# A change to a kernel

A Trainium2 kernel in raw Bass. Each change is traced through the code before it is run; then its result is given, and at the end why.

## The inputs

From the reference program:

~~~python
kernel_name = 'mk_conv_seq_d4_conv_nchw512_r2_e73aa4'
~~~

The reference program's inputs, by name, type and shape:

~~~text
x: float32 [4, 256, 32, 32]
L0_conv_Wq: float32 [32, 256]
L0_conv_bq: float32 [32]
L0_conv_Wk: float32 [32, 256]
L0_conv_bk: float32 [32]
L0_conv_Wv: float32 [256, 256]
L0_conv_bv: float32 [256]
L0_conv_gamma: float32 []
L0_conv_bn_w: float32 [256]
L0_conv_bn_b: float32 [256]
L1_conv_gamma: float32 [256]
L1_conv_beta: float32 [256]
L1_conv_qkv_w: float32 [768, 256]
L1_conv_qkv_b: float32 [768]
L1_conv_proj_w: float32 [256, 256]
L1_conv_proj_b: float32 [256]
L2_conv_gn_w: float32 [256]
L2_conv_gn_b: float32 [256]
L2_conv_qkv_w: float32 [768, 256]
L2_conv_qkv_b: float32 [768]
L2_conv_proj_w: float32 [256, 256]
L2_conv_proj_b: float32 [256]
L3_conv_norm_scale: float32 [256]
L3_conv_norm_bias: float32 [256]
L3_conv_qkv_w: float32 [768, 256]
L3_conv_qkv_b: float32 [768]
L3_conv_proj_w: float32 [256, 256]
L3_conv_proj_b: float32 [256]
~~~

## The kernel

This version passes the check below. Parts that the changes do not touch are left out, as marked.

~~~python
from contextlib import ExitStack
import concourse.bass as bass
from concourse import mybir
ALU = mybir.AluOpType
ACT = mybir.ActivationFunctionType
AX = mybir.AxisListType
F32 = mybir.dt.float32
F32R = mybir.dt.float32r
BF16 = mybir.dt.bfloat16
B, C, N = 4, 256, 1024
PART = 128
CT = C // PART
NT = N // PART
HALF = N // 2
HEADS, CH = 8, 32
QUADH = 4
GROUPS = HEADS // QUADH
K0 = C // 8
STACK = 3 * CH
EPS = 1e-5
STEPS = 2 * NT * QUADH
# ... lines 22 to 30 left out
def attention_stack(nc, x, w0, w1, w2, w3, wp1, wp2, wp3, par_d, ident_d, gmat_d, out):
    with ExitStack() as ctx:
        def sb(name, shape, dt=F32, scope=ctx):
            return scope.enter_context(nc.sbuf_tensor(name, shape, dt))
        def sem(name):
            return ctx.enter_context(nc.semaphore(name))
        X = sb("X", [PART, B, CT, N])
        XH = sb("XH", [PART, CT, N], F32R)
# ... lines 39 to 41 left out
        BST = sb("BST", [PART, CT, 2, 6])
        GST = sb("GST", [PART, CT, 2])
        SC = sb("SC", [PART, CT, 2])
        PAR = sb("PAR", [PART, NPAR])
        ident = sb("identity", [PART, PART])
        gmat = sb("group_mean", [PART, PART])
# ... lines 48 to 51 left out
        MV = sb("MV", [PART, CT, 2])
        TMP = sb("TMP", [PART, CT])
        BNS = sb("BNS", [PART, CT, B * 2, 6])
        psD = ctx.enter_context(nc.psum_tensor("psD", [PART, 2, N], F32))
        psA = ctx.enter_context(nc.psum_tensor("psA", [PART, 2, HALF], F32))
        psO = ctx.enter_context(nc.psum_tensor("psO", [PART, 2, HALF], F32))
# ... lines 58 to 60 left out
        out_v = out.rearrange("b (t p) n -> p b t n", p=PART)
        w_dram = [w.rearrange("(t p) n -> p t n", p=PART) for w in (w0, w1, w2, w3)]
        wp_dram = [None] + [w.rearrange("(t p) n -> p t n", p=PART) for w in (wp1, wp2, wp3)]
        x_loaded = [sem(f"x_loaded_{b}") for b in range(B)]
        w_loaded = [sem(f"w_loaded_{layer}") for layer in range(3)]
        wp_loaded = [None] + [sem(f"wp_loaded_{layer}") for layer in (1, 2, 3)]
        mean_done, stat_done, factors_done = sem("means_done_23"), sem("stat_done_23"), sem("factors_done_23")
# ... lines 68 to 74 left out
        def wait(e, s, value):
            if not isinstance(value, int) or value > 0:
                e.wait_ge(s, value)
        def norm_statistics(e, xb):
            for t in range(CT):
                for h in range(2):
                    e.bn_stats(BST[:, t, h, :], xb[:, t, h * HALF:(h + 1) * HALF])
            e.drain()
            for t in range(CT):
                last = e.bn_aggr(MV[:, t, :], BST[:, t, :, :].rearrange("p a b -> p (a b)"))
            return last
        def squares(e, norm):
            e.wait_ge(mean_done, norm + 1)
            e.tensor_tensor(TMP[:, :], MV[:, :, 0], MV[:, :, 0], ALU.mult)
            e.tensor_copy(GST[:, :, 0], MV[:, :, 0])
            e.drain()
            e.tensor_tensor(GST[:, :, 1], TMP[:, :], MV[:, :, 1], ALU.add).then_inc(stat_done, 1)
# ... lines 92 to 105 left out
        def single_heads():
            with ExitStack() as stage:
# ... lines 108 to 114 left out
                PR = sb("P", [PART, 2, N], F32, stage)
# ... lines 116 to 130 left out
                SCB = sb("SCB", [PART, CT, B, 2], F32, stage)
# ... lines 132 to 141 left out
                def one_head(layer):
# ... lines 143 to 153 left out
                    xn_done, xh_done, xl_done = sem("xn_done" + n), sem("xh_done" + n), sem("xl_done" + n)
# ... lines 155 to 184 left out
                    with nc.Block() as block:
# ... lines 186 to 388 left out
                            def input_low(b):
                                for t in range(CT):
                                    e.wait_ge(xh_done, CT * b + t + 1)
                                    if L1:
                                        e.wait_ge(xn_done, CT * b + t + 1)
                                    src = XN[:, t * N:(t + 1) * N] if L1 else X[:, b, t, :]
                                    e.tensor_tensor(XL[:, t, :], src, XH[:, t, :].bitcast(F32), ALU.subtract).then_inc(xl_done, 1)
# ... lines 396 to 509 left out
                        def _(e):
                            def input_high(b):
                                for t in range(CT):
                                    if b and t == 0:
                                        e.wait_ge(unit_full, index["v", 1, b - 1] + 1)
                                    if L1:
                                        e.wait_ge(bn_done, CT * b + t + 1)
                                        e.activation(XH[:, t, :], X[:, b, t, :], ACT.Identity, scale=SCB[:, t, b, 0:1],
                                                     bias=SCB[:, t, b, 1:2]).then_inc(xh_done, 1)
                                    else:
                                        e.wait_ge(x_loaded[b], 16)
                                        e.activation(XH[:, t, :], X[:, b, t, :], ACT.Copy).then_inc(xh_done, 1)
                            def next_input():
                                e.wait_ge(factors_done, 1)
                                e.wait_ge(unit_full, index["v", 1, B - 1] + 1)
                                for t in range(CT):
                                    e.activation(XH[:, t, :], X[:, 0, t, :], ACT.Identity, scale=SC[:, t, 0:1],
                                                 bias=SC[:, t, 1:2]).then_inc(xh8_done, 1)
                                    e.activation(X[:, 0, t, :], X[:, 0, t, :], ACT.Identity, scale=SC[:, t, 0:1],
                                                 bias=SC[:, t, 1:2]).then_inc(xn8_done, 1)
                            def high(i, b):
                                u = ("k", i, b)
                                e.wait_ge(unit_full, index[u] + 1)
                                p = PART if L1 else 2 * K0
                                if not L1:
                                    wait(e, stacked, 16 * STACK_DMAS * b)
                                hi = k_terms(i)[0] if L1 else KL[0:p, 0, :]
                                bias = par("bqk1", 4)[:, i:i + 1] if L1 else par("bqk0", 1, p)
                                e.activation(hi, psD[0:p, index[u] % 2, :], ACT.Identity, bias=bias).then_inc(unit_high, 1)
                            def values_high(i, b):
                                u = ("v", i, b)
                                e.wait_ge(unit_full, index[u] + 1)
                                tiles = slice(i * (NT // 2), (i + 1) * (NT // 2))
                                e.activation(VH[:, tiles, :].rearrange("p t c -> p (t c)"), psD[:, index[u] % 2, :],
                                             ACT.Copy).then_inc(unit_high, 1)
                            def exponent(i, b):
                                g = NT * b + i
                                e.wait_ge(max_done, g + 1)
                                wait(e, t_full, g - 1)
# ... lines 549 to 556 left out
                            def attended_high(b, h, c):
                                e.wait_ge(av_full, CT * (2 * b + h) + c + 1)
                                if (b or h) and c == 0:
                                    e.wait_ge(unit_full, index["p", 1 - h, b - 1 + h] + 1)
                                e.activation(AH[:, c, :], psO[:, c, :], ACT.Identity,
                                             bias=par("bv1", 2)[:, c:c + 1]).then_inc(a_high, 1)
# ... lines 563 to 598 left out
                        def _(e):
                            def input_low(b):
                                for t in range(CT):
                                    e.wait_ge(xh_done, CT * b + t + 1)
                                    e.wait_ge(xn_done, CT * b + t + 1)
                                    e.tensor_tensor(XL[:, t, :], XN[:, t * N:(t + 1) * N], XH[:, t, :].bitcast(F32),
                                                    ALU.subtract).then_inc(xl_done, 1)
# ... lines 606 to 610 left out
                            def norm(i, b):
# ... lines 612 to 615 left out
                            def eight_head_weights(part):
                                if part == 0:
                                    e.wait_ge(w_loaded[2], 16)
                                    e.wait_ge(unit_full, index["v", 1, B - 1] + 1)
# ... lines 620 to 629 left out
                            def next_weights(part):
                                if part == 0:
                                    e.wait_ge(w_loaded[1], 16)
                                    e.wait_ge(unit_full, index["v", 1, B - 1] + 1)
# ... lines 634 to 640 left out
                                else:
                                    e.wait_ge(wp_loaded[1], 16)
# ... lines 643 to 678 left out
                        def _(e):
# ... lines 680 to 684 left out
                            e.dma_start(X[:, 0], x_v[:, 0]).then_inc(x_loaded[0], 16)
                            for tile, d in ((PAR, par_d), (ident, ident_d), (gmat, gmat_d)):
                                e.dma_start(tile[:, :], d).then_inc(s_const, 16)
                            for b in range(1, B):
                                e.dma_start(X[:, b], x_v[:, b]).then_inc(x_loaded[b], 16)
                            e.wait_ge(w_low[0], 1)
                            e.dma_start(raw(1), w_dram[1]).then_inc(w_loaded[1], 16)
                            e.dma_start(raw_wp1, wp_dram[1]).then_inc(wp_loaded[1], 16)
                            for b in range(B):
                                e.wait_ge(unit_low, lows["k", 0, b])
                                if b >= 2:
                                    e.wait_ge(unit_full, index["s", NT - 1, b - 2] + 1)
                                for dst, src in stack_copies(b % 2):
                                    e.dma_start(dst, src).then_inc(stacked, 16)
                            e.wait_ge(stacked, 16 * STACK_DMAS * B)
                def stack_copies(slot):
                    k, q = slice(0, K0), slice(K0, 2 * K0)
                    for row, part in ((0, KL), (1, QL), (2, KL)):
                        yield KH[row * K0:(row + 1) * K0, slot, :].bitcast(F32), part[k, 0, :].bitcast(F32)
                    for row, part in ((0, KL), (1, KL), (2, QL)):
                        yield QH[row * K0:(row + 1) * K0, slot, :].bitcast(F32), part[q, 0, :].bitcast(F32)
                one_head(0)
# ... lines 707 to 738 stand in the diff
            return psD[:, i // 2, i % 2 * HALF:(i % 2 + 1) * HALF]
        def score_bank(s, p):
            i = (s + p) % SCORE_BANKS
# ... lines 742 to 770 stand in the diff
                phase(r * 2 + 2, 0, r * 2 + 3, 1, 3, r, odd, proj=proj, norm=r + 2, norm_b=norm_b)
            two, three = (2, 2, 2, 2), (3, 3, 3, 3)
            phase(None, None, 0, 0, 0, None, two, norm=0, norm_b=0)
            phase(0, 0, 1, 1, 1, None, two, norm=1, norm_b=1)
            with e.Fori(0, B - 2) as r:
                two_phases(r, two, two, r, r + 2)
            two_phases(B - 2, two, (2, 3, 3, 2), B - 2, 0)
            two_phases(B - 1, three, (3, 3, 3, 2), B - 1, 1)
            with e.Fori(B, ROUNDS - 1) as r:
                two_phases(r, three, three, r - B, (r + 2) % B)
            phase(NGRP - 1, 1, None, None, 4, None, three)
        def eight_heads():
            with ExitStack() as stage:
                eight_heads_in(stage)
        def eight_heads_in(stage):
# ... lines 786 to 792 stand in the diff
            A = sb("A", [PART, CT, N], F32, stage)
            WP = sb("WP", [PART, CT, C], F32, stage)
            VT = sb("VT", [PART, N], F32, stage)
# ... lines 796 to 802 stand in the diff
            scale = CH ** -0.5
            n = "_23"
            w3_staged = SH[:, :, :].rearrange("p t n -> p (t n)")[:, 0:CT * 3 * C].rearrange("p (t n) -> p t n", t=CT)
            w3_loaded, w3_high, w3_split = sem("w3_loaded"), sem("w3_high"), sem("w3_split")
            d_full = sem("unit_full" + n)
            vec_free, act_free = sem("unit_taken_by_vector" + n), sem("unit_taken_by_scalar" + n)
            st_full, exp_done = sem("scores_full" + n), sem("exp_done" + n)
            av_done, sum_done, out_done = sem("av_done" + n), sem("sum_done" + n), sem("out_done" + n)
            xn_done, xh_done, xl_done, ones_set = xn8_done, xh8_done, xl8_done, sem("ones_row_set" + n)
            high_done, low_done, row_dma = sem("qk_high" + n), sem("qk_low" + n), sem("max_row_filled" + n)
            stack_dma = [sem(f"stack_filled{n}_head{q}") for q in range(QUADH)]
            s_out = sem("stored" + n)
            def stacks_filled(e, G, heads=range(QUADH)):
                for q in heads:
                    wait(e, stack_dma[q], (G + 1) * STACK_DMAS * 16)
            def units_full(G, u):
                names = [x[0] for x in UNITS[2 + G % 2]]
                return base_of("all", 2 + G % 2, G // 2 - 1) + len(names) - names[::-1].index(u)
            with nc.Block() as block:
                @block.tensor
                def _(e):
                    def weigh(P, p, h, j):
                        if j == 0:
                            wait(e, out_done, 2 * P + h)
                        wait(e, exp_done, STEPS * P + QUADH * (NT * h + j + 1))
                        source = PR[:, j % 4, :].rearrange("p (q n) -> p q n", q=QUADH)
                        for q in range(QUADH):
                            cols = slice(CH * q, CH * q + CH)
                            mm = e.matmul(psO[cols, 0, :], V[:, p, j, cols], source[:, q, :], start=(j == 0), stop=(j == NT - 1))
                        if j < NT - DIRECT:
                            mm.then_inc(av_done, 1)
                    def sums(full, P, h):
                        for j in (NT - 1, NT - 2, NT):
                            if j == NT:
                                wait(e, sum_done, ADDS * (2 * P + h + 1))
                            source = PA[:, :] if j == NT else PR[:, j % 4, :]
                            source = source.rearrange("p (q n) -> p q n", q=QUADH)
                            for q in range(QUADH):
                                mm = e.matmul(full[CH * q:CH * q + CH, :], ones[:, 0:CH], source[:, q, :],
                                              start=(j == NT - 1), stop=(j == NT))
                            if j == NT - 2:
                                mm.then_inc(av_done, 1)
                        return mm
                    def all_taken(place, r, k):
                        engine = "scalar" if k > 0 and UNITS[place][k - 1][0] in "vwkqKQ" else "vector"
                        count = min(k, 0) + taken(UNITS[place], max(k, 0), engine)
                        wait(e, act_free if engine == "scalar" else vec_free, base_of(engine, place, r) + count)
                    def project(out_ap, column, h):
                        mv = slice(h * HALF, (h + 1) * HALF)
                        return split_products(e, out_ap, [(w[:, t, column:column + PART], xx[:, t, mv])
                                                          for w, xx in ((WH, XH), (WL, XH), (WH, XL)) for t in range(CT)])
                    def output(out_ap, i, group_halves, layer):
                        o, mv = slice(i // 2 * PART, (i // 2 + 1) * PART), slice(i % 2 * HALF, (i % 2 + 1) * HALF)
# ... lines 856 to 870 stand in the diff
                                wait(e, xl_done, group - gg + CT)
                                if layers[1] == 3:
                                    e.wait_ge(w3_split, 1)
                            mm = project(full, 2 * PART * gg + PART * (u in "qQ"), i)
                        elif u == "z":
                            mm = sums(full, P - i, i)
                        elif u == "v":
                            mm = project(full, 2 * C + PART * g, i)
                        elif u == "w":
                            halves_v = [j for j, (name, _, _) in enumerate(UNITS[place]) if name == "v"]
                            all_taken(place, r, halves_v[i] + 1)
# ... lines 882 to 917 stand in the diff
                            for j, at in WEIGH:
                                if at + HALF_STEPS - STEPS == s and not (isinstance(P, int) and P == 0):
                                    weigh(P - 1, 1 - p, 1, j)
                                for h in range(2):
                                    if at + HALF_STEPS * h == s:
                                        weigh(P, p, h, j)
                    def tail():
# ... lines 925 to 935 stand in the diff
                def _(e):
                    def take_half(full, p, h):
                        out_ap = A[:, p, h * HALF:(h + 1) * HALF]
                        e.transpose(ST[:, :], full).then_inc(vec_free, 1)
                        e.drain()
                        e.reciprocal(RT[:, :], ST[:, 0:HALF:CH])
                        e.drain()
                        e.transpose(out_ap, RT[:, :].unsqueeze(2).broadcast_to([PART, HALF // CH, CH]))
                        e.drain()
                        e.tensor_tensor(out_ap, psO[:, 0, :], out_ap, ALU.mult).then_inc(out_done, 1)
                    def add_residual(i, b, full, layer):
                        c = i // 2
# ... lines 948 to 972 stand in the diff
                    def phase(P, p, G, g, place, r, layers, proj=None, norm=None, norm_b=None):
# ... lines 974 to 1008 stand in the diff
                            e.wait_ge(d_full, units_full(NGRP // 2 - 1, "v"))
                            e.activation(WH[:, :, :], w3_staged, ACT.Copy).then_inc(w3_high, 1)
                            return
                        u, _, i = UNITS[place][k]
                        group, gg = (G + 1, 1 - g) if u in "KQ" else (G, g)
                        which, mv = int(u in "qQ"), slice(i * HALF, (i + 1) * HALF)
                        if what == "high":
                            e.drain()
                            e.activation(SH[:, which, :].bitcast(F32R), SL[:, which, :], ACT.Copy).then_inc(high_done, 1)
                            return
                        full = bank(place, k)
                        e.wait_ge(d_full, base_of("all", place, r) + k + 1)
                        if u == "w":
                            wait(e, av_done, (G - 1) * 2 * PIECES)
                            e.activation(V[:, g, i * NT // 2:(i + 1) * NT // 2, :].rearrange("p t c -> p (t c)"), full,
                                         ACT.Copy).then_inc(act_free, 1)
                        else:
                            if u == "K" and i == 0:
                                stacks_filled(e, G)
                            bias = (par(f"bv{layers[0]}", 2)[:, g:g + 1] if u == "v"
                                    else par(f"bqk{layers[1]}", 4)[:, 2 * gg + which:2 * gg + which + 1])
                            e.activation(VT[:, mv] if u == "v" else SL[:, which, mv], full, ACT.Identity,
                                         bias=bias).then_inc(act_free, 1)
                    def phase(P, p, G, g, place, r, layers, proj=None, norm=None, norm_b=None):
                        events = []
                        for k, (u, at, i) in enumerate(UNITS[place]):
                            if u in "vwkqKQ":
                                step = -int(-at // 1) + 1
                                if P is not None:
                                    assert -int(-UNITS[place][k + BANKS][1] // 1) >= step
                                events.append((step, 0, "unit", k))
# ... lines 1040 to 1048 stand in the diff
                                run(*x[2:], place, r, G, g, norm, norm_b, layers)
                            return
                        for s in range(STEPS):
                            J = s // QUADH
                            if s % QUADH == 0:
                                wait(e, av_done, weighed(P, J - 4))
                                if J >= 4:
                                    h, j = (J - 4) // NT, (J - 4) % NT
# ... lines 1057 to 1076 stand in the diff
                        xb = batch(norm_b)
                        for c in range(CT):
                            e.wait_ge(xh_done, CT * norm + c + 1)
                            e.wait_ge(xn_done, CT * norm + c + 1)
                            e.tensor_tensor(XL[:, c, :], xb[:, c, :] if layer == 2 else SL[:, c, :],
                                            XH[:, c, :].bitcast(F32), ALU.subtract).then_inc(xl_done, 1)
                    def low(group, which):
                        wait(e, high_done, group * 2 + which + 1)
# ... lines 1085 to 1093 stand in the diff
                            return
                        for h in range(2):
                            for j in range(1, ADDS + 1):
                                J = h * NT + j
                                wait(e, exp_done, STEPS * P + QUADH * (J + 1))
                                if j == 1 and not (isinstance(P, int) and P == h == 0):
                                    before = [k for k, (u, _, i) in enumerate(UNITS[place]) if u == "z" and i == 1 - h][0]
                                    e.wait_ge(d_full, base_of("all", place, r) + before + 1)
                                if j > 1:
                                    wait(e, sum_done, ADDS * (2 * P + h) + j - 1)
# ... lines 1104 to 1115 stand in the diff
                @block.sync
                def _(e):
# ... lines 1118 to 1124 stand in the diff
                        for q in range(QUADH):
                            rows = slice(CH * q, CH * (q + 1))
                            for r in range(3):
# ... lines 1128 to 1149 stand in the diff
        eight_heads()
def laid_out(inputs):
    import numpy as np
    f = {k: np.asarray(v) for k, v in inputs.items()}
    ident = np.eye(PART, dtype=np.float32)
    gmat = np.kron(np.eye(PART // 8), np.full((8, 8), 1 / 8)).astype(np.float32)
    par = np.zeros((PART, NPAR), np.float32)
# ... lines 1157 to 1170 left out
    rows = np.arange(3 * C).reshape(HEADS, 3, CH)
    parts = [rows[g * QUADH:(g + 1) * QUADH, k].reshape(-1) for g in range(GROUPS) for k in (1, 0)]
    orders[2] = orders[3] = np.concatenate(parts + [rows[:, 2].reshape(-1)])
    norm = {1: ("gamma", "beta"), 2: ("gn_w", "gn_b"), 3: ("norm_scale", "norm_bias")}
# ... lines 1175 to 1191 left out
def kernel(**inputs):
# ... lines 1193 to 1196 left out
    args = [nc.dram_tensor(k, a.shape, mybir.dt.from_np(a.dtype), kind="ExternalInput").ap() for k, a in arrays.items()]
    args.append(nc.dram_tensor("out", (B, C, N), F32, kind="ExternalOutput").ap())
# ... lines 1199 to 1201 left out
~~~

## The check

Each version is built for the chip and then run in the instruction-level simulator with its race detector on. The run must end, and the outputs must be finite and agree with the reference within bounds. A version can fail by a data race, a semaphore race, a deadlock, NaN or inf, wrong values, a read of memory that it has not written, or a refusal by the build. The simulator fills memory that was never written with NaN and refuses most reads of bytes that still belong to an earlier tile.

## Change 1, to the kernel above

~~~diff
--- before.py
+++ after.py
@@ -707,32 +707,38 @@
                 one_head(1)
         ROUNDS = 2 * B
         NGRP = ROUNDS * GROUPS
-        M_AT = (6, 58)
-        HOLES = [(35, 38)]
-        XN_AT = 12
-        HALVES_AT = {"v": (0, 1), "w": (3.5, 5), "K": (28, 29.3), "Q": (30.6, 31.9), "p": (14.5, 17.5, 20.5, 23.5),
-                     "z": (34.9, 2.9)}
+        EARLY = 8
+        LAG = 3
+        ROWS = QUADH * NT // 2
+        XN_AT = (32, 34, 36, 36)
+        BN_AT = (8.5, 10.5, 12.5, 14.5)
+        SIDE_AT = [{"v": (15.7, 39.2), "w": (44, 55.2), "K": (8.4, 19.4), "Q": (45.7, 57)},
+                   {"v": (6.8, 14.4), "w": (38.9, 47.8), "K": (39.7, 53), "Q": (56, 57.5), "p": (15.5, 36.5, 12.7, 23.8)}]
+        Z_AT = (39, 1)
+        FIRST_AT = {"k": (0.1, 0.2), "q": (0.3, 0.4), "v": (1, 1.1), "w": (2, 2.1), "K": (8, 10), "Q": (12, 14)}
+        W3_AT = 28
         BANKS = 4
         SCORE_BANKS = 3
-        def side_units(g, first):
-            halves = dict(HALVES_AT)
-            if g == 0 and first:
-                halves |= {"k": (0.5, 0.5), "q": (0.6, 0.6), "v": (1, 1), "w": (2, 2)}
-            if g == 1:
-                halves["s"] = (2.4, 2.4)
-            if g == 0 or first:
-                del halves["p"]
-            units = [(u, at, i) for u, ats in halves.items() for i, at in enumerate(ats)]
-            if first:
-                units = [x for x in units if x[0] != "z" or g == 1 and x[2] == 0]
-            n = QUADH * NT * 2
-            spacing = (M_AT[1] - M_AT[0] - sum(b - a for a, b in HOLES)) / n
-            for i in range(n):
-                at = M_AT[0] + i * spacing
-                for a, b in HOLES:
-                    at += (b - a) * (at > a)
-                units.append(("m", at, i))
-            units.append(("T", M_AT[1] + 1.5, 0))
+        def side_units(g, first=False, last=False):
+            early, late = (0 if last else EARLY), (0 if first and g == 0 else 2 * ROWS - EARLY)
+            tiles = ([("late", a) for a in range(2 * ROWS - late, 2 * ROWS)]
+                     + [("first", a) for a in range(0 if last else 2 * ROWS)] + [("late", a) for a in range(early)])
+            if first and g == 0:
+                halves, step = FIRST_AT, 1
+                ats = [6 + i for i in range(len(tiles))]
+            else:
+                halves, step = dict({} if last else SIDE_AT[g]), STEPS / (4 * ROWS)
+                halves["z"] = Z_AT
+                if first:
+                    del halves["p"]
+                ats = [(i + 0.5) * step - 1 for i in range(len(tiles))]
+            units = [(u, at, i) for u, at_halves in halves.items() for i, at in enumerate(at_halves)]
+            if first and g:
+                units = [x for x in units if x[0] != "z" or x[2] == 0]
+            for (kind, a), at in zip(tiles, ats):
+                units.append(("a" if kind == "late" else "m", at, a))
+                if a == 2 * ROWS - 1:
+                    units.append(("t" if kind == "late" else "T", at + (LAG + 0.01) * step, 0))
             return sorted(units, key=lambda x: x[1])
         def bank(place, k):
             i = (BASE["all"][place] + k) % BANKS
@@ -742,29 +748,29 @@
             return psA[:, i, :] if i < 2 else psO[:, 1, :]
         def taken(units, k, engine):
             return sum((u in "vwkqKQ") == (engine == "scalar") for u, _, _ in units[:k])
-        UNITS = [side_units(0, True), side_units(1, True), side_units(0, False), side_units(1, False),
-                 [("z", HALVES_AT["z"][1], 1), ("z", HALVES_AT["z"][0], 0)]]
+        UNITS = [side_units(0, True), side_units(1, True), side_units(0), side_units(1), side_units(0, last=True)]
         BASE = {"all": [sum(len(u) for u in UNITS[:i]) for i in range(5)]}
         for _e in ("scalar", "vector"):
             BASE[_e] = [sum(taken(u, len(u), _e) for u in UNITS[:i]) for i in range(5)]
         LOOP = {k: v[4] - v[2] for k, v in BASE.items()}
         TAIL = {k: v[2] + LOOP[k] * (ROUNDS - 1) for k, v in BASE.items()}
         assert LOOP["all"] % BANKS == 0
-        assert all("".join(x[0] for x in u[-BANKS:]) == "m" * (BANKS - 1) + "T" for u in UNITS[:4])
+        assert all(x[0] in "amtTzp" for u in UNITS[:4] for x in u[-BANKS:])
         def base_of(kind, place, r):
             if place == 4:
                 return TAIL[kind]
             return BASE[kind][place] if r is None else r * LOOP[kind] + BASE[kind][place]
         def units_taken(G, u):
-            place, r = (G, None) if G < 2 else (2 + G % 2, G // 2 - 1)
+            place, r = (G, None) if G < 2 else (2 + G % 2, G // 2 - 1) if G < NGRP else (4, None)
             units = UNITS[place]
             return base_of("vector", place, r) + taken(units, [x[0] for x in units].index(u) + 1, "vector")
-        WEIGH = [(0, 13), (1, 13), (2, 18), (3, 18), (4, 26), (5, 26), (6, 33), (7, 33)]
+        WEIGH = [(0, 10), (1, 17), (2, 22), (3, 25), (4, 29), (5, 29), (6, 33), (7, 33)]
         PIECES = NT - 1
         def weighed(P, J):
             h, j = J // NT, J % NT
             return PIECES * 2 * P + PIECES * h + min(j + 1, PIECES)
         HALF_STEPS = STEPS // 2
+        AFTER = len(UNITS[4])
         def all_phases(e, phase):
             def two_phases(r, even, odd, proj, norm_b):
                 phase(r * 2 + 1, 1, r * 2 + 2, 0, 2, r, even)
@@ -786,7 +792,7 @@
             SH = sb("SH", [PART, 2, N], F32, stage)
             SL = sb("SL", [PART, 2, N], F32, stage)
             KS = sb("KS", [PART, 2, QUADH, N], F32R, stage)
-            QS = sb("QS", [PART, 2, QUADH, N], F32R, stage)
+            QS = sb("QS", [PART, 2, 2, QUADH, HALF], F32R, stage)
             V = sb("V", [PART, GROUPS, NT, PART], F32, stage)
             PR = sb("PR", [PART, 4, QUADH * HALF], F32, stage)
             PA = sb("PA", [PART, QUADH * HALF], F32, stage)
@@ -796,7 +802,7 @@
             ST = sb("sums_turned", [PART, HALF], F32, stage)
             RT = sb("inverses_turned", [PART, HALF // CH], F32, stage)
             MX = sb("MX", [PART, 32], F32, stage)
-            MROW = sb("MROW", [32, PART], F32R, stage)
+            MROW = sb("MROW", [ROWS, PART], F32R, stage)
             MXH = BNS[:, :, :, :].rearrange("p a b c -> p (a b c)")[:, 0:2 * 32].rearrange("p (h q t) -> p h q t", h=2, q=QUADH)
             def batch(b):
                 return X[:, b] if isinstance(b, int) else X[:, bass.ds(b, 1)].rearrange("p b t n -> p (b t) n")
@@ -856,15 +862,12 @@
                         wait(e, out_done, group_halves)
                         e.wait_ge(wp_loaded[layer], 16)
                         return split_products(e, out_ap, [(WP[:, t, o], A[:, t, mv]) for t in range(CT)])
-                    def unit(place, r, k, P, G, g, t, layers):
+                    def unit(place, r, k, P, p, G, g, norm, layers):
                         u, _, i = UNITS[place][k]
                         full = bank(place, k)
                         if place or k >= BANKS:
                             all_taken(place, r, k - BANKS + 1)
-                        if u == "s":
-                            wait(e, stat_done, t + 1)
-                            mm = e.matmul(full[:, 0:2], gmat[:, :], GST[:, i, :], start=True, stop=True)
-                        elif u in "kqKQ":
+                        if u in "kqKQ":
                             group, gg = (G, g) if u in "kq" else (G + 1, 1 - g)
                             if u in "kK" and i == 0:
                                 wait(e, xh_done, group - gg + CT)
@@ -882,36 +885,41 @@
                             for n in range(NT // 2):
                                 st = slice(i * HALF + n * PART, i * HALF + (n + 1) * PART)
                                 mm = e.transpose(full[:, n * PART:(n + 1) * PART], VT[:, st], ident[:, :])
-                        elif u == "m":
-                            q, tile, h = i // (2 * NT), i // 2 % NT, i % 2
-                            if i % (2 * NT) == 0:
+                        elif u in "am":
+                            q, tile, h = i // NT, i // 2 % (NT // 2), i % 2
+                            group = p if u == "a" and place and i >= EARLY else g
+                            if u == "m" and i % NT == 0:
                                 stacks_filled(e, G, [q])
-                            mm = e.matmul(full, QS[0:STACK, g, q, tile * PART:(tile + 1) * PART],
-                                          KS[0:STACK, g, q, h * HALF:(h + 1) * HALF], start=True, stop=True)
-                        elif u == "T":
-                            all_taken(place, r, k)
-                            mm = e.transpose(full[0:QUADH * NT, 0:PART], MX[:, :], ident[:, :])
+                            mm = e.matmul(full, QS[0:STACK, group, int(u == "a"), q, tile * PART:(tile + 1) * PART],
+                                          KS[0:STACK, group, q, h * HALF:(h + 1) * HALF], start=True, stop=True)
+                        elif u in "tT":
+                            maxima = [j for j, (name, _, a) in enumerate(UNITS[place]) if (name, a) == ("a" if u == "t" else "m", 2 * ROWS - 1)]
+                            all_taken(place, r, maxima[0] + 1)
+                            mm = e.transpose(full[0:ROWS, 0:PART], MX[:, ROWS * (u == "t"):ROWS * (u == "t") + ROWS], ident[:, :])
+                            if u == "t" and norm is not None:
+                                e.wait_ge(stat_done, norm + 1)
+                                for c in range(CT):
+                                    mm = e.matmul(full[:, PART + 2 * c:PART + 2 * c + 2], gmat[:, :], GST[:, c, :], start=True, stop=True)
                         else:
-                            mm = output(full, i, t, layers[3])
+                            mm = output(full, i, 2 * P, layers[3])
                         mm.then_inc(d_full, 1)
                     def phase(P, p, G, g, place, r, layers, proj=None, norm=None, norm_b=None):
                         todo = [(at, k) for k, (_, at, _) in enumerate(UNITS[place])]
                         def next_unit():
-                            k = todo.pop(0)[1]
-                            unit(place, r, k, P, G, g, norm if UNITS[place][k][0] == "s" else None if P is None else P * 2,
-                                 layers)
+                            unit(place, r, todo.pop(0)[1], P, p, G, g, norm, layers)
                         if P is None:
                             while todo:
                                 next_unit()
                             return
                         if isinstance(P, int) and P == 0:
                             e.wait_ge(ones_set, 16)
-                        wait(e, row_dma, (P + 1) * 16)
                         for s in range(STEPS):
                             h, j, q = s // (NT * QUADH), s // QUADH % NT, s % QUADH
+                            if s % HALF_STEPS == 0:
+                                wait(e, row_dma, (2 * P + h + 1) * 16)
                             wait(e, exp_done, STEPS * P + s - (1 if p == 0 and s < 2 else SCORE_BANKS - 1))
                             e.matmul(score_bank(s, p), KS[0:STACK + 1, p, q, j * PART:(j + 1) * PART],
-                                     QS[0:STACK + 1, p, q, h * HALF:(h + 1) * HALF],
+                                     QS[0:STACK + 1, p, h, q, :],
                                      start=True, stop=True).then_inc(st_full, 1)
                             while todo and todo[0][0] <= s:
                                 next_unit()
@@ -925,11 +933,11 @@
                         for j, at in WEIGH:
                             if at + HALF_STEPS >= STEPS:
                                 weigh(NGRP - 1, 1, 1, j)
-                        e.wait_ge(vec_free, TAIL["vector"] + 1)
-                        sums(bank(4, 2), NGRP - 1, 1).then_inc(d_full, 1)
+                        e.wait_ge(vec_free, TAIL["vector"] + AFTER - BANKS + 1)
+                        sums(bank(4, AFTER), NGRP - 1, 1).then_inc(d_full, 1)
                         for i in range(2 * CT):
-                            e.wait_ge(vec_free, TAIL["vector"] + max(i, 2))
-                            output(bank(4, 3 + i), i, 2 * NGRP, 3).then_inc(d_full, 1)
+                            e.wait_ge(vec_free, TAIL["vector"] + AFTER + i - BANKS + 2)
+                            output(bank(4, AFTER + 1 + i), i, 2 * NGRP, 3).then_inc(d_full, 1)
                     all_phases(e, phase)
                     tail()
                 @block.vector
@@ -948,25 +956,26 @@
                         xb = batch(b)[:, c, i % 2 * HALF:(i % 2 + 1) * HALF]
                         return e.scalar_tensor_tensor(out=xb, in0=full, scalar=par(f"bp{layer}", 2)[:, c:c + 1],
                                                       in1=xb, op0=ALU.add, op1=ALU.add)
-                    def take(place, r, k, p, G, g, proj, layers):
+                    def take(place, r, k, P, p, G, g, proj, norm, layers):
                         u, _, i = UNITS[place][k]
                         e.wait_ge(d_full, base_of("all", place, r) + k + 1)
                         full = bank(place, k)
-                        if u == "s":
-                            e.tensor_copy(MV[:, i, :], full[:, 0:2]).then_inc(vec_free, 1)
-                        elif u == "m":
-                            q, tile, h = i // (2 * NT), i // 2 % NT, i % 2
+                        if u in "am":
+                            q, tile, h = i // NT, i // 2 % (NT // 2) + (NT // 2) * (u == "a"), i % 2
                             top = e.tensor_reduce(MXH[:, h, q, tile:tile + 1], full, AX.X, ALU.max)
-                            if i == 2 * QUADH * NT - 1:
-                                e.drain()
-                                top = e.tensor_reduce(MX[:, :].rearrange("p (q t) -> p q t", q=QUADH),
-                                                      MXH.rearrange("p h q t -> p q t h"), AX.X, ALU.max)
+                            if i == 2 * ROWS - 1:
+                                tiles = slice((NT // 2) * (u == "a"), (NT // 2) * (u == "a") + NT // 2)
+                                e.drain()
+                                top = e.tensor_reduce(MX[:, ROWS * (u == "a"):ROWS * (u == "a") + ROWS].rearrange("p (q t) -> p q t", q=QUADH),
+                                                      MXH[:, :, :, tiles].rearrange("p h q t -> p q t h"), AX.X, ALU.max)
                             top.then_inc(vec_free, 1)
                         elif u == "z":
                             take_half(full, p ^ i, i)
-                        elif u == "T":
-                            wait(e, row_dma, G * 16)
-                            e.tensor_scalar(MROW[:, :], full[0:QUADH * NT, 0:PART], -1.0, None,
+                        elif u in "tT":
+                            if u == "t" and norm is not None:
+                                e.tensor_copy(MV[:, :, :].rearrange("p t k -> p (t k)"), full[:, PART:PART + 2 * CT])
+                            wait(e, row_dma, (2 * G if u == "T" else 2 * P + 1) * 16)
+                            e.tensor_scalar(MROW[:, :], full[0:ROWS, 0:PART], -1.0, None,
                                             ALU.mult).then_inc(vec_free, 1)
                         else:
                             add_residual(i, proj, full, layers[3]).then_inc(vec_free, 1)
@@ -974,35 +983,43 @@
                         events = [(at, 0, k, "unit") for k, (u, at, i) in enumerate(UNITS[place])
                                   if u not in "vwkqKQ"]
                         if norm is not None and P is not None:
-                            events.append((-1, 0, 0, "stats"))
+                            events += [(at, 0, k, "stats") for k, at in enumerate(BN_AT)]
                         for _, _, k, what in sorted(events):
                             if what == "stats":
-                                wait(e, xn_done, CT * norm)
-                                norm_statistics(e, batch(norm_b)).then_inc(mean_done, 1)
+                                if k == 0:
+                                    wait(e, xn_done, CT * norm)
+                                e.bn_stats(BST[:, k // 2, k % 2, :], batch(norm_b)[:, k // 2, k % 2 * HALF:(k % 2 + 1) * HALF])
+                                if k == 2 * CT - 1:
+                                    e.drain()
+                                    for t in range(CT):
+                                        last = e.bn_aggr(MV[:, t, :], BST[:, t, :, :].rearrange("p a b -> p (a b)"))
+                                    last.then_inc(mean_done, 1)
                             else:
-                                take(place, r, k, p, G, g, proj, layers)
+                                take(place, r, k, P, p, G, g, proj, norm, layers)
                     all_phases(e, phase)
-                    e.wait_ge(d_full, TAIL["all"] + 3)
-                    take_half(bank(4, 2), 1, 1)
+                    e.wait_ge(d_full, TAIL["all"] + AFTER + 1)
+                    take_half(bank(4, AFTER), 1, 1)
                     for i in range(2 * CT):
-                        e.wait_ge(d_full, TAIL["all"] + 4 + i)
-                        add_residual(i, B - 1, bank(4, 3 + i), 3).then_inc(vec_free, 1)
+                        e.wait_ge(d_full, TAIL["all"] + AFTER + 2 + i)
+                        add_residual(i, B - 1, bank(4, AFTER + 1 + i), 3).then_inc(vec_free, 1)
                     e.drain()
                 @block.scalar
                 def _(e):
                     def input_ready(place, r, G, norm, layers):
                         e.wait_ge(factors_done, norm + 1)
                         if place:
-                            used = [u for u, _, _ in UNITS[place]].index("v") + 1
+                            used = [x[::2] for x in UNITS[place]].index(("v", 1)) + 1
                             e.wait_ge(d_full, base_of("all", place, r) + used)
                             if layers[2] == 3:
                                 stacks_filled(e, G)
                     def run(what, k, place, r, G, g, norm, norm_b, layers):
                         if what == "x":
-                            c, xb = k, batch(norm_b)[:, k, :]
+                            c, xb = k // 2, batch(norm_b)[:, k // 2, :]
                             xn, sc = xb if layers[2] == 2 else SL[:, c, :], SC[:, c, :]
-                            e.activation(XH[:, c, :], xb, ACT.Identity, scale=sc[:, 0:1], bias=sc[:, 1:2]).then_inc(xh_done, 1)
-                            e.activation(xn, xb, ACT.Identity, scale=sc[:, 0:1], bias=sc[:, 1:2]).then_inc(xn_done, 1)
+                            if k % 2 == 0:
+                                e.activation(XH[:, c, :], xb, ACT.Identity, scale=sc[:, 0:1], bias=sc[:, 1:2]).then_inc(xh_done, 1)
+                            else:
+                                e.activation(xn, xb, ACT.Identity, scale=sc[:, 0:1], bias=sc[:, 1:2]).then_inc(xn_done, 1)
                             return
                         if what == "weights":
                             e.wait_ge(w3_loaded, 16)
@@ -1040,9 +1057,9 @@
                                 if i == 1 and u in "kqKQ":
                                     events.append((step + 1 if P is not None else step, 1, "high", k))
                         if norm is not None and P is not None:
-                            events += [(XN_AT + 3 + 2 * c, 0, "x", c) for c in range(CT)]
+                            events += [(at, 0, "x", i) for i, at in enumerate(XN_AT)]
                         if layers[0] != layers[1]:
-                            events.append((XN_AT, 0, "weights", 0))
+                            events.append((W3_AT, 0, "weights", 0))
                         events.sort()
                         if P is None:
                             for x in events:
@@ -1057,20 +1074,18 @@
                                     wait(e, sum_done, ADDS * (2 * P + h) + min(max(j, 1), ADDS))
                                 else:
                                     wait(e, sum_done, ADDS * 2 * P)
-                            if norm is not None and s == XN_AT + 3:
+                            if norm is not None and s == XN_AT[0]:
                                 input_ready(place, r, G, norm, layers)
                             wait(e, st_full, STEPS * P + s + 1)
                             e.activation(PR[:, J % 4, (s % QUADH) * HALF:(s % QUADH + 1) * HALF], score_bank(s, p),
                                          ACT.Exp, scale=scale).then_inc(exp_done, 1)
                             while events and events[0][0] <= s:
-                                assert events[0][2] != "x" or s == events[0][0] and events[0][3] * 2 + XN_AT + 3 == s
                                 run(*events.pop(0)[2:], place, r, G, g, norm, norm_b, layers)
                     all_phases(e, phase)
                 @block.gpsimd
                 def _(e):
                     def factors(norm, place, r, layer):
-                        names = [u for u, _, _ in UNITS[place]]
-                        after = len(names) - names[::-1].index("s")
+                        after = [u for u, _, _ in UNITS[place]].index("t") + 1
                         e.wait_ge(vec_free, base_of("vector", place, r) + taken(UNITS[place], after, "vector"))
                         norm_factors_of(e, layer)
                     def input_low(norm, norm_b, layer):
@@ -1085,9 +1100,6 @@
                         e.tensor_tensor(SL[:, which, :].bitcast(F32R), SL[:, which, :], SH[:, which, :],
                                         ALU.subtract).then_inc(low_done, 1)
                     def phase(P, p, G, g, place, r, layers, proj=None, norm=None, norm_b=None):
-                        if norm is not None and P is not None:
-                            squares(e, norm)
-                            factors(norm, place, r, layers[2])
                         if P is None:
                             for which in range(4):
                                 low(which // 2, which % 2)
@@ -1104,12 +1116,15 @@
                                 e.tensor_tensor(PA[:, :], PR[:, (J - 1) % 4, :] if j == 1 else PA[:, :],
                                                 PR[:, J % 4, :], ALU.add).then_inc(sum_done, 1)
                                 if norm is not None and h == 0 and j == 3:
-                                    input_low(norm, norm_b, layers[2])
-                                if layers[0] != layers[1] and h == 0 and j == 3:
+                                    squares(e, norm)
+                            if norm is not None and h == 0:
+                                factors(norm, place, r, layers[2])
+                                input_low(norm, norm_b, layers[2])
+                                if layers[0] != layers[1]:
                                     e.wait_ge(w3_high, 1)
                                     e.tensor_tensor(WL[:, :, :], w3_staged, WH[:, :, :].bitcast(F32),
                                                     ALU.subtract).then_inc(w3_split, 1)
-                            if G is not None and h == 0:
+                            if G is not None and h == 1:
                                 for which in range(2):
                                     low(G + 1, which)
                     all_phases(e, phase)
@@ -1118,7 +1133,7 @@
                     e.dma_start(KS[STACK:STACK + 1].rearrange("p g q n -> p (g q n)").bitcast(F32),
                                 ones[0:2 * QUADH * NT, :]).then_inc(ones_set, 16)
                     e.dma_start(WP[:, :, :], wp_dram[2]).then_inc(wp_loaded[2], 16)
-                    for G in range(NGRP):
+                    def stack(G):
                         g = G % 2
                         e.wait_ge(low_done, 2 * (G + 1))
                         wait(e, st_full, STEPS * (G - 1))
@@ -1128,22 +1143,31 @@
                                 dst = slice(CH * r, CH * (r + 1))
                                 e.dma_start(KS[dst, g, q, :].bitcast(F32),
                                             (SH, SL, SH)[r][rows, 0, :]).then_inc(stack_dma[q], 16)
-                                e.dma_start(QS[dst, g, q, :].bitcast(F32),
-                                            (SH, SH, SL)[r][rows, 1, :]).then_inc(stack_dma[q], 16)
-                        if G == NGRP // 2 - 1:
-                            stacks_filled(e, G)
+                                e.dma_start(QS[dst, g, :, q, :].bitcast(F32),
+                                            (SH, SH, SL)[r][rows, 1, :].rearrange("p (h n) -> p h n", h=2)).then_inc(stack_dma[q], 16)
+                    def maxima(G, h):
+                        e.wait_ge(vec_free, units_taken(G + h, "Tt"[h]))
+                        e.dma_start(QS[STACK:STACK + 1, G % 2, h, :, :].rearrange("p q n -> p (q n)").bitcast(F32),
+                                    MROW[:, :].bitcast(F32)).then_inc(row_dma, 16)
+                    stack(0)
+                    stack(1)
+                    maxima(0, 0)
+                    for P in range(NGRP):
+                        maxima(P, 1)
+                        if P == NGRP // 2:
+                            e.wait_ge(d_full, units_full(P + 1, "p"))
+                            e.dma_start(WP[:, :, :], wp_dram[3]).then_inc(wp_loaded[3], 16)
+                        if P + 1 < NGRP:
+                            maxima(P + 1, 0)
+                        if P + 2 < NGRP:
+                            stack(P + 2)
+                        if P + 2 == NGRP // 2 - 1:
+                            stacks_filled(e, P + 2)
                             e.dma_start(w3_staged, w_dram[3]).then_inc(w3_loaded, 16)
-                        if G == NGRP // 2 + 1:
-                            e.wait_ge(d_full, units_full(G, "p"))
-                            e.dma_start(WP[:, :, :], wp_dram[3]).then_inc(wp_loaded[3], 16)
-                        b = G // 2 - 2 - B
-                        if g == 0 and b >= 0:
+                        b = P // 2 - 1 - B
+                        if P % 2 == 0 and b >= 0:
                             e.dma_start(out_v[:, b], X[:, b]).then_inc(s_out, 16)
-                        e.wait_ge(vec_free, units_taken(G, "T"))
-                        e.dma_start(QS[STACK:STACK + 1, g, :, :].rearrange("p q n -> p (q n)").bitcast(F32),
-                                    MROW[:, :].bitcast(F32)).then_inc(row_dma, 16)
-                    e.dma_start(out_v[:, B - 2], X[:, B - 2]).then_inc(s_out, 16)
-                    e.wait_ge(vec_free, TAIL["vector"] + 3 + 2 * CT)
+                    e.wait_ge(vec_free, TAIL["vector"] + AFTER + 1 + 2 * CT)
                     e.dma_start(out_v[:, B - 1], X[:, B - 1]).then_inc(s_out, 16)
                     e.wait_ge(s_out, 16 * B)
         single_heads()
~~~

### Trace

1. The diff in order.
   - Schedule tables: `M_AT`, `HOLES`, `HALVES_AT` give way to `EARLY`, `LAG`, `ROWS`, `SIDE_AT`, `Z_AT`, `FIRST_AT`, `W3_AT`. `side_units` now emits "m" and "a" tiles, "T" and "t". The "s" unit goes.
   - `UNITS[4]`, the bank assertion, `units_taken`, `WEIGH` and `AFTER` change.
   - `QS` becomes `[PART, 2, 2, QUADH, HALF]` and `MROW` gets 16 rows.
   - PE: "a"/"m" scores, "t"/"T" transposes, statistics matmuls inside "t", two `row_dma` waits per phase, tail indices.
   - Vector: half-sized maxima, MV copy inside "t", spread `bn_stats`, tail indices.
   - Scalar: four "x" events at `XN_AT`, weights at 28.
   - Gpsimd: `squares`, `factors`, `input_low` and `low` move.
   - Sync: `stack`, `maxima` and a new order of WP, w3 and output DMAs.

2. Counts. STEPS = 64 and ROWS = 16. A steady phase holds 24 late + 32 first + 8 early = 64 tiles, spaced 1 and placed at i-0.5. Place 2 has 64 + t + T + 10 = 76 units and place 3 has 80, so LOOP is 156, divisible by 4. Place 0 has 53, place 1 has 75, place 4 has 24 + t + 2 = 27 = `AFTER`. The last four units of places 0 to 3 are all vector units, so the assertion holds.

3. Do the scalar bank assertions hold? In place 3, Q at 57.5 has step 59, and the fourth unit after it is "a" at 59.5, ceiling 60. Q at 56 has step 57 against ceiling 58. w at 38.9 has step 40 against 41. Place 2, w at 55.2 has 57 against 58. These tightest cases close.

4. Is MROW overwritten before its DMA reads it? DMA order is maxima(0,0), (0,1), (1,0), (1,1). "T" for G is number 2G and waits `2 * G`; "t" in phase P is number 2P+1 and waits `2 * P + 1`. `units_taken(P + 1, "t")` names the phase running P, with place 4 for P = 15. The 16 rows are q*4+tile, which flatten to q*512 + n, the layout of `QS[..., h, q, :]`. This closes.

5. Is MXH or MX stale? "m" uses tiles 0-3 and "a" tiles 4-7, and each final reduce follows `e.drain()`. MX columns 0-15 and 16-31 are separate, and `all_taken(place, r, maxima[0] + 1)` holds the transpose. Early "a" tiles of the next group come at 55.5 and later, behind the `e.drain()` of the last "m" tile at 54.5, which orders them after the reduce at 22.5. Closed.

6. Are the statistics in the "t" bank sound? The transpose fills columns 0-127 and the matmuls 128-131. The Trainium skill's PSUM page states that a starting matmul clears bits and not data, so the transpose stays. PE waits `stat_done` at norm+1, and the copy follows `d_full`. Mean work ends at 14.5, squares run after the third add, and "t" is at 25.51: no cycle.

7. Do XH and SL get overwritten early? `input_ready` at step 32 waits for unit ("v", 1), placed at 14.4, and in layer 3 for the stack DMAs. K at 39.7 waits `xl_done`, so gpsimd has read SL before K rewrites it. For w3, WH is written after the last v of group 7 (14.4), and K waits `w3_split`. WP's reload waits for the last p of phase 8, at 36.5, ahead of T at 57.51. Closed.

8. Does the new `Z_AT = (39, 1)` agree with the new `WEIGH`? For half 0, j=6 and j=7 are weighed at 33 and "z" comes at 39, so all products are issued. For half 1 the positions are at+32: 42, 49, 54, 57, 61, 61, 65, 65. The last two satisfy `at + HALF_STEPS - STEPS == s` at s = 1 of the next phase.

9. What does PE issue at s = 1? The loop does the score matmul, then `while todo and todo[0][0] <= s: next_unit()`, then `for j, at in WEIGH:`. In phase P = 1 (place 2), todo begins with "a" at -0.5, "a" at 0.5, "z" i=1 at 1. Since 1 <= 1, z is issued at s = 1, ahead of `weigh(0, 0, 1, 6)` and `weigh(0, 0, 1, 7)`. The old z at 2.9 was issued at s = 3, after the weighs at 1.

10. Is there a wait that orders vector's use of psO after those two weighs? `mm = sums(full, P - i, i)` followed by `then_inc(d_full, 1)` signals only matmuls up to sums. `take` waits `base_of(...) + k + 1`, the count of z itself. `take_half` then transposes the sums, drains, and runs `e.tensor_tensor(out_ap, psO[:, 0, :], out_ap, ALU.mult)`. It waits for nothing further. The two weighs write `psO[cols, 0, :]`, wait only on `exp_done`, and check `out_done` only when j == 0. Neither side waits for the other: PE writes and vector reads one PSUM bank unordered, and the value lacks products j = 6 and 7 if vector reads first. The PSUM page names such an overlap as a collision.

11. Could bank reuse order them by chance? The next side units wait on `vec_free`, which z's take increments at its first transpose, before the psO read; they hold PE behind vector, not vector behind the weighs. They also follow the weighs in PE order. It stays open.

12. A second hole in the same place: `sums` begins with j = NT-1, reading `PR[:, 3, :]` (J = 15), and has no exp wait for it; the weigh of j = 7 used to supply it. At P = 1, p = 1, the score wait at s = 1 is 64 + 1 - 2 = 63 exps. The 64th, which fills the q = 3 part of slot 3, is not awaited, and gpsimd's adds wait only through J = 13. PE can read PR while scalar writes it.

13. The tail still issues its weighs before `sums`, which shows the intended order; tail waits TAIL + 27 - 4 + 1 match bank reuse. No size changes by more than a few bytes, and no build refusal or deadlock appears.

14. Weighing: the psO conflict is present on every phase from P = 1, whatever the timing, as the lack of any wait is structural. Wrong values could follow, but the race detector should report unordered accesses first, on PR slot 3 or psO bank 0. The forecast is a data race.

Verdict before the run: it fails with a data race (chance of passing: 4 in 100).

### Result

The version failed with a data race.

~~~text
RaceCondition: Single-core race (core 0)
READ(PR) without proper synchronization with prior op WRITE(PR) which is Activation instruction #294, but this READ is only synchronized with Activation instructions through #293.
Prior Instruction I-12716 : ACT Activation wait:S[scores_full_23]>=64 out=[dt.float32@PR_set+7680:[[8192, 128], [1, 512]]] in=[dt.float32@psA_set:[[1024, 128], [1, 512]], 0, 0.1767766952966369, 0] func=ActivationFunctionType.Exp  update:S[exp_done_23]++1
Current Instruction I-4992 :  PE Matmult out=[dt.float32@psD_set+197632:[[2048, 32], [1, 512]]] in=[dt.float32@PR_set+7680:[[8192, 128], [1, 512]], dt.float32@ones_set:[[128, 128], [1, 32]]] start_tensor_calc=True stop_tensor_calc=False tile_size=(128, 32) tile_position=(0, 96) 
~~~

## Trying a fix

Step 12 found this fault: Matmult I-4992 is the q = 3 sums product reading PR slot 3, offset 7680 (3*2048+3*512), and activation #294 is the unawaited last exponent. `Z_AT = (39, 1)` put `sums` before `weigh` j = 7; placing z between 1 and 1.5 also closes step 10.

~~~diff
--- before.py
+++ after.py
@@ -715,5 +715,5 @@
         SIDE_AT = [{"v": (15.7, 39.2), "w": (44, 55.2), "K": (8.4, 19.4), "Q": (45.7, 57)},
                    {"v": (6.8, 14.4), "w": (38.9, 47.8), "K": (39.7, 53), "Q": (56, 57.5), "p": (15.5, 36.5, 12.7, 23.8)}]
-        Z_AT = (39, 1)
+        Z_AT = (39, 1.25)
         FIRST_AT = {"k": (0.1, 0.2), "q": (0.3, 0.4), "v": (1, 1.1), "w": (2, 2.1), "K": (8, 10), "Q": (12, 14)}
         W3_AT = 28
~~~

At s = 1 the test 1.25 <= s fails, so both weighs run first, with the wait for all exponents of the previous phase; z follows at s = 2. Unit order is unchanged, since its neighbours stand at 0.5 and 1.5, so banks and counts stay. The exponent at s = 8 needs the count from `sums`, already issued. Phases after P = 1 have not been run, and a hidden fault there is the main risk. Chance of passing: 80 in 100.

The patched version passed the check.

The run confirms that placing z after both weighs satisfies the check in every phase; the patched version was not run on a chip. It cures the fault: `sums` now follows the weigh that waits for all exponents, and z's `d_full` count covers the last products into `psO`. For `PR` alone the step would be enough: at s = 2 the score wait in front of z is already `STEPS * P` in both parities. No added wait guards `psO`, so the order of z and the weighs there still rests on the two tables.

## Why change 1 failed

Where no barrier stands between them, a reader must be ordered after its producer: by a wait for a count that includes the producer, on itself or on an earlier instruction of its engine, by a chain of such waits through another engine, or, where both are on one engine, by an explicit drain between them. The message and the code give this rule; the Trainium skill's architecture page adds that engines synchronise only through semaphores, so a chip could read `PR` before it is written (not run). Before the change, z at 2.9 was issued at step 3, behind the weighs at step 1, and inherited their wait; the score wait at step 3, `STEPS * P + 1`, also covered every exponent of the previous phase.

The trace in hindsight. The trace's forecast was right, and steps 9 and 12 decided it. Step 12's "only through J = 13" rests on the left-out `ADDS`, but the read precedes the `sum_done` wait anyway. The bare shortfall of exps arises where p = 1; for p = 0 the score wait at s = 1 already reaches `STEPS * P`.

Step 10's conflict on `psO[:, 0, :]` follows from the code in either parity, though the message does not name it and no run showed it alone.

To carry over. When a schedule table moves a consumer earlier, find which earlier instructions on the same engine supplied its wait, and recompute the semaphore count in force at the new step, for each parity of the phase.
